# A change to a kernel

A Trainium2 kernel in raw Bass. Each change is traced through the code before it is run; then its result is given, and at the end why.

## The inputs

From the reference program:

~~~python
kernel_name = 'mk_xattn_seq_d1_seqx_r8_1af5b7'
_drawn_inputs = setup_inputs
def setup_inputs(seed: int=0):
    np.random.seed(seed)
    _w = jnp.asarray
    def _rec_inputs():
        import jax
        import jax.numpy as jnp
        _rk = jax.random.key(seed)
        x = -0.0002928 + 1 * jax.random.normal(jax.random.fold_in(_rk, 1), (16, 100, 128), jnp.float32)
        _lenS = 100 - jax.random.randint(jax.random.fold_in(_rk, 7), (16,), 0, max(1, 100 // 4) + 1, jnp.int32)
        _lenS2 = 1444 - jax.random.randint(jax.random.fold_in(_rk, 8), (16,), 0, max(1, 1444 // 4) + 1, jnp.int32)
        _ctx_1024P = jax.random.normal(jax.random.fold_in(_rk, 11), (16, 16, 128), jnp.float32)
        _ctx_1024c = jax.random.dirichlet(jax.random.fold_in(_rk, 511), 0.3 * jnp.ones((16,), jnp.float32), (16, 1444))
        _ctx_1024t = jnp.einsum('bsk,bkd->bsd', _ctx_1024c, _ctx_1024P)
        _ctx_1024t = _ctx_1024t * jax.lax.rsqrt(jnp.mean(jnp.square(_ctx_1024t)) + 1e-12) * 0.953939
        ctx_1024 = -1.39393e-06 + 0.999914 * (_ctx_1024t + 0.3 * jax.random.normal(jax.random.fold_in(_rk, 611), (16, 1444, 128), jnp.float32))
        return (x, ctx_1024)
    x, ctx_1024 = _rec_inputs()
    def _L0_xattn_setup():
        import jax, jax.numpy as jnp
        import numpy as np
        NUM_HEADS = 16
        NEG = jnp.float32(-2 ** 32 + 1)
        key = jax.random.key(seed)
        ks = jax.random.split(key, 6)
        B, S, D = (2, 256, 128)
        init = (2.0 / (D + D)) ** 0.5
        return {'queries': jax.random.normal(ks[0], (B, S, D), jnp.float32), 'keys': jax.random.normal(ks[1], (B, S, D), jnp.float32), 'values': jax.random.normal(ks[2], (B, S, D), jnp.float32), 'Wq': jax.random.normal(ks[3], (D, D), jnp.float32) * init, 'bq': jnp.zeros((D,), jnp.float32), 'Wk': jax.random.normal(ks[4], (D, D), jnp.float32) * init, 'bk': jnp.zeros((D,), jnp.float32), 'Wv': jax.random.normal(ks[5], (D, D), jnp.float32) * init, 'bv': jnp.zeros((D,), jnp.float32)}
    _L0_xattn_all = _L0_xattn_setup()
    _L0_xattn_in = {k: v for k, v in _L0_xattn_all.items() if k in ('Wq', 'bq', 'Wk', 'bk', 'Wv', 'bv')}
    del _L0_xattn_all
    return {'x': x, 'ctx_1024': ctx_1024, 'L0_xattn_Wq': _L0_xattn_in['Wq'], 'L0_xattn_bq': _L0_xattn_in['bq'], 'L0_xattn_Wk': _L0_xattn_in['Wk'], 'L0_xattn_bk': _L0_xattn_in['bk'], 'L0_xattn_Wv': _L0_xattn_in['Wv'], 'L0_xattn_bv': _L0_xattn_in['bv']}
def setup_inputs(seed=0):
    import zlib
    import numpy as np
    out = dict(_drawn_inputs(seed))
    spreads = {'L0_xattn_bq': (0.0, 0.8), 'L0_xattn_bk': (0.0, 2.0), 'L0_xattn_bv': (0.0, 0.1)}
    factors = {}
    for name, (base, spread) in spreads.items():
        noise = np.random.default_rng([zlib.crc32(name.encode()), seed]).standard_normal(out[name].shape)
        drawn = base * np.exp(spread * noise) if base else spread * noise
        out[name] = jnp.asarray(drawn.astype(out[name].dtype))
    for name, factor in factors.items():
        out[name] = (out[name] * factor).astype(out[name].dtype)
    return out
~~~

## The kernel

This version passes the check below. Parts that the changes do not touch are left out, as marked.

~~~python
from contextlib import ExitStack
import concourse.bass as bass
from concourse import mybir
F32 = mybir.dt.float32
F32R = mybir.dt.float32r
I32 = mybir.dt.int32
ALU = mybir.AluOpType
ACT = mybir.ActivationFunctionType
AX = mybir.AxisListType
P = 128
BANK = 512
SLOTS = 4
HEADS = 16
QUAD = 4
PAIR = 2
VCOLS = 32
TILE = 64
SCORE_SLOTS = 3
# ... lines 19 to 22 left out
WARM_UPS = 9
# ... lines 24 to 36 left out
):
    B, SQ, D = x.shape
    SK = ctxT.shape[2]
    DH = D // HEADS
    SCALE = 1.0 / DH ** 0.5
    KT = -(-SK // P)
    SKP = KT * P
    KTILE = -(-SK // KT)
    SKT = KT * KTILE
    QUADS = HEADS // QUAD
    PAIRS = HEADS // PAIR
    HALVES = 2
    HALF_PAIRS = PAIRS // HALVES
    HALF_QUADS = QUADS // HALVES
    UNITS = KT * HALVES
    TILES = P // TILE
    TILE_HEADS = QUAD // TILES
    TCOLS = TILE_HEADS * SQ
    QCOLS = QUAD * SQ
    PCOLS = PAIR * SQ
    VW = D + 1
    VGROUP = 3
    VGROUPS = KT // VGROUP
    KCHUNKS = SKP // BANK
    KPARTS = 4
    KCOLS = SK // KPARTS
    assert KPARTS * KCOLS == SK and KCHUNKS <= KPARTS
    QB = 4
    QGROUPS = B // QB
    assert D == P and DH * QUAD == 32 and VGROUP * VW <= BANK and HALF_PAIRS * VCOLS == P
    assert UNITS % SCORE_SLOTS == 0 and UNITS % PROB_SLOTS == 0 and B % 2 == 0 and B % QB == 0
    assert LEAD == SCORE_SLOTS and UNITS % LEAD == 0
    assert QB * SQ <= BANK and 2 * QB * SQ <= SK and QGROUPS <= QUADS and QCOLS <= BANK and HALVES * PCOLS <= BANK
# ... lines 70 to 88 stand in the diff
            return ctx.enter_context(nc.sbuf_tensor(name, shape, dt))
        def sem(name):
            return ctx.enter_context(nc.semaphore(name))
# ... lines 92 to 95 left out
        wv_sb = sb("wv_sb", [P, VW])
        bq_sb = sb("bq_sb", [P, 1])
        bk_sb = sb("bk_sb", [P, 1])
# ... lines 99 to 105 stand in the diff
        queryT = sb("queryT", [P, B * SQ])
        query_rep = sb("query_rep", [P, QUADS, B * SQ], F32R)
        query_bd = sb("query_bd", [P, 2, QUADS, TCOLS], F32R)
        k_raw = sb("k_raw", [P, SKP])
        k_cent = sb("k_cent", [P, SKP])
        k_high = sb("k_high", [P, SK], F32R)
        k_low = sb("k_low", [P, SK], F32R)
        k_parts = sb("k_parts", [P, 2, QUADS, SKT], F32R)
        k_chunk_max = sb("k_chunk_max", [P, KPARTS])
        k_max = sb("k_max", [P, B])
        late_high = sb("late_high", [P, QGROUPS - 1, QB * SQ], F32R)
        late_low = sb("late_low", [P, QGROUPS - 1, QB * SQ], F32R)
        v_biased = sb("v_biased", [P, VGROUPS, VGROUP, D])
        keep = sb("keep", [P, KT])
        values = sb("values", [P, 2, KT, PAIRS, VCOLS])
# ... lines 121 to 133 left out
        ones = sb("ones", [P, P])
# ... lines 135 to 150 left out
        q_high = k_parts[:, 1, 0, 0:QB * SQ]
        q_low = k_parts[:, 1, 1, 0:QB * SQ]
        psum = ctx.enter_context(nc.psum_tensor("psum", [P, SCORE_SLOTS * HALF_QUADS + 2, BANK], F32))
        scores_ps = psum[:, 0:SCORE_SLOTS * HALF_QUADS, :].rearrange("p (a b) c -> p a b c", b=HALF_QUADS)
        o_ps = psum[:, SCORE_SLOTS * HALF_QUADS, :]
        work_ps = psum[:, SCORE_SLOTS * HALF_QUADS + 1, :]
# ... lines 157 to 161 left out
        bq_loaded = sem("bq_loaded")
        bk_loaded = sem("bk_loaded")
        wk_loaded = sem("wk_loaded")
        wv_loaded = sem("wv_loaded")
        first_keys_loaded = [sem(f"first_keys_loaded{c}") for c in range(KCHUNKS)]
        key_loaded = [sem("even_keys_loaded"), sem("odd_keys_loaded")]
        pads_zeroed = sem("pads_zeroed")
# ... lines 169 to 172 left out
        values_zeroed = sem("values_zeroed")
        ident_ready = sem("ident_ready")
        mask_step = sem("mask_step")
        q_projected = sem("q_projected")
# ... lines 177 to 187 stand in the diff
        groups_made = sem("groups_made")
        mask_padded = sem("mask_padded")
        rows_grouped = sem("rows_grouped")
# ... lines 191 to 196 left out
        first_evacuated = sem("first_evacuated")
        work_filled = sem("work_filled")
        work_free = sem("work_free")
        k_max_ready = sem("k_max_ready")
        first_k_low = sem("first_k_low")
        k_high_ready = sem("k_high_ready")
        k_cent_ready = sem("k_cent_ready")
        k_low_ready = sem("k_low_ready")
# ... lines 205 to 214 left out
        den_masked = sem("den_masked")
        o_half_normed = sem("o_half_normed")
        out_ready = sem("out_ready")
# ... lines 218 to 225 stand in the diff
        g_x_loaded = sem("g_x_loaded")
        g_loaded = sem("g_loaded")
        g_projected = sem("g_projected")
# ... lines 229 to 258 left out
        def store_last(eng, half, pieces):
            eng.wait_ge(out_ready, B + half)
            for c in pieces:
                at = c * VCOLS
                eng.dma_start(by_spans(out, B - 1, c)[:, half], residual[at:at + SPAN, (B - 1) % 2, half]
                              ).then_inc(out_stored, 16)
        def pairs_loop(eng, first, last, body):
            with nc.Fori(0, (last - first) // 2, engines=[eng.engine], hint_back_edge=True) as i:
                for k in range(2):
                    body(first + k + 2 * i, (first + k) % 2)
        def general_path(eng, body, after=lambda: None):
            eng.wait_ge(path_chosen, 1)
            passed = eng.value_load(bounded[0:1, 0:1], min_val=0, max_val=B)
            with eng.If(passed < B):
                with nc.Fori(0, B, engines=[eng.engine]) as b:
                    body(b)
# ... lines 275 to 280 stand in the diff
            def load_keys(b, parity):
                sp.dma_start(keyT[:, parity, 0:SK], row(ctxT, b)).then_inc(key_loaded[parity], 16)
            def replicate(parity, source, slots, at=0):
                for s in slots:
                    sp.dma_start(k_parts[s:P:SLOTS, parity, :, at:SK].bitcast(F32),
                                 source[:, at:SK].bitcast(F32)).then_inc(k_replicated, 16)
            def spread_keys(b, parity):
                sp.wait_ge(k_high_ready, b + 1)
                replicate(parity, k_high, (0, 2))
                sp.wait_ge(k_low_ready, 2 * b + 1)
                replicate(parity, k_low, (1, 3))
            def load_residual(b, parity):
                for c in range(HALF_PAIRS):
                    at = c * VCOLS
                    sp.dma_start(residual[at:at + SPAN, parity], by_spans(x, b, c)
                                 ).then_inc(residual_loaded[parity], 16)
            def store(b, parity):
                sp.wait_ge(out_ready, b + 1)
                for c in range(HALF_PAIRS):
# ... lines 300 to 328 stand in the diff
            load_keys(3, 1)
            sp.wait_ge(scores_ready, UNITS)
            spread_keys(2, 0)
            for ready, source, slots in ((late_high_ready, late_high, (0, 1)), (late_split, late_low, (2, 3))):
                sp.wait_ge(ready, 1)
                for n in slots:
                    sp.dma_start(query_rep[n:P:SLOTS, :, QB * SQ:].bitcast(F32),
                                 source[:].rearrange("p g n -> p (g n)").bitcast(F32)).then_inc(late_replicated, 16)
            def batch(b, parity, load=True, spread=True):
                store(b - 1, 1 - parity)
                if load:
                    sp.wait_ge(work_filled, works_before(b) + VGROUPS)
                    load_keys(b + 3, 1 - parity)
                sp.wait_ge(out_stored, 16 * HALF_PAIRS * b)
                load_residual(b + 1, 1 - parity)
                if spread:
                    sp.wait_ge(scores_ready, UNITS * (b + 1))
# ... lines 346 to 352 left out
            sp.wait_ge(out_stored, 16 * HALF_PAIRS * (B + 1))
            def general(b):
                sp.dma_start(g_x, row(x, b)).then_inc(g_x_loaded, 16)
                sp.dma_start(keyT[:, 0, 0:SK], row(ctxT, b)).then_inc(g_loaded, 16)
                sp.wait_ge(g_out_made, b + 1)
                sp.dma_start(row(out, b), g_out).then_inc(g_stored, 16)
            general_path(sp, general, lambda: sp.wait_ge(g_stored, 16 * B))
        @block.gpsimd
        def _(pool):
            nc.gpsimd.memset(quad_base[:], 1.0).then_inc(base_step, 1)
            pool.wait_ge(base_step, 1)
            nc.gpsimd.affine_select(out=quad_base[:], in_=quad_base[:], compare_op=ALU.is_equal, fill=0.0, base=0,
                                    pattern=[[-1, QUADS], [-QUADS, 32]], channel_multiplier=1).then_inc(base_step, 1)
# ... lines 366 to 371 left out
            nc.gpsimd.memset(keyT[:, :, SK:SKP], 0.0).then_inc(pads_zeroed, 1)
            nc.gpsimd.memset(wv_sb[:, D:VW], 1.0).then_inc(pads_zeroed, 1)
# ... lines 374 to 378 left out
            nc.gpsimd.memset(values[:, 0, :, :, PAIR * DH + 1:], 0.0).then_inc(values_zeroed, 1)
            nc.gpsimd.memset(k_parts[:, :, :, SK:SKT].bitcast(F32), 0.0).then_inc(pads_zeroed, 1)
            nc.gpsimd.memset(residual[:], 0.0).then_inc(pads_zeroed, 1)
# ... lines 382 to 384 left out
            for g in range(QGROUPS):
                nc.gpsimd.memset(group_mask[g * VCOLS:(g + 1) * VCOLS, g:g + 1], 1.0).then_inc(groups_made, 1)
            pool.wait_ge(groups_made, 1 + QGROUPS)
            nc.gpsimd.memset(row_pick[:], 1.0).then_inc(rows_picked, 1)
            pool.wait_ge(rows_picked, 1)
            for c in range(HALF_PAIRS):
                rows = slice(c * VCOLS, (c + 1) * VCOLS)
                nc.gpsimd.affine_select(out=row_pick[rows], in_=row_pick[rows], compare_op=ALU.is_equal, fill=0.0,
                                        base=0, pattern=[[0, HALF_PAIRS], [-1, VCOLS]], channel_multiplier=1
                                        ).then_inc(rows_picked, 1)
# ... lines 395 to 410 stand in the diff
                    nc.scalar.activation(target, psum[:, Q_BANKS[g], 0:QB * SQ], ACT.Relu, bias=bq_sb[:]
                                         ).then_inc(q_relued, 1)
            act.wait_ge(ones_ready, 1)
            nc.scalar.activation(unused[:], ones[:, 0:1], ACT.Exp).then_inc(table_loaded, 1)
            act.wait_ge(first_keys_loaded[KCHUNKS - 1], 16)
            act.wait_ge(first_xT_loaded, 16)
            act.dma_start(xT_sb[:, QB * SQ:].rearrange("p (b q) -> p b q", q=SQ), xT[:, QB:, :]
# ... lines 418 to 433 stand in the diff
                    if not isinstance(b, int) or b > 0 or u >= PROB_SLOTS:
                        act.wait_ge(pv_done, UNITS * b + u + 1 - PROB_SLOTS)
# ... lines 436 to 444 stand in the diff
            store_last(act, 1, range(1, HALF_PAIRS, 2))
            def general(b):
                with nc.Fori(0, HEADS, engines=[act.engine]) as h:
                    n = b * HEADS + h
                    act.wait_ge(g_masked, 4 * n + 4)
                    nc.scalar.activation(g_scores[:, 0:SK], g_scores[:, 0:SK], ACT.Exp, bias=g_stat[:, 1:2],
# ... lines 451 to 453 left out
        def _(pe):
            def work(index):
                if not isinstance(index, int) or index > 0:
                    pe.wait_ge(work_free, index)
            def project_keys(bank, parity, at, to):
                for m in range(0, P, VCOLS):
                    mm = nc.tensor.matmul(bank[m:m + VCOLS, 0:to - at], wk_mixed[:, m:m + VCOLS],
                                          keyT[:, parity, at:to], start=True, stop=True)
                return mm
            def project_values(bank, parity, g, n):
                at = (g * VGROUP + n) * KTILE
                for m in range(0, KTILE, VCOLS):
                    end = min(m + VCOLS, KTILE)
                    mm = nc.tensor.matmul(bank[m:end, n * VW:(n + 1) * VW],
                                          keyT[:, parity, at + m:at + end], wv_sb[:], start=True, stop=True)
                return mm
            def prepare(b, parity, k, index):
# ... lines 471 to 473 left out
                if k < KPARTS:
                    mm = project_keys(work_ps, parity, k * KCOLS, (k + 1) * KCOLS)
                else:
                    for n in range(VGROUP):
                        mm = project_values(work_ps, parity, k - KPARTS, n)
# ... lines 479 to 485 stand in the diff
                mm.then_inc(work_filled, 1)
            def pick_rows(index):
                work(index)
                pe.wait_ge(rows_picked, 1 + HALF_PAIRS)
                pe.wait_ge(rows_grouped, 1)
                nc.tensor.matmul(work_ps[:, 0:SPANS * B], row_pick[:].rearrange("p c r -> p (c r)"),
                                 group_rows[:].rearrange("p g n -> p (g n)"), start=True, stop=True
                                 ).then_inc(work_filled, 1)
            def scores(b, parity, u):
# ... lines 495 to 503 stand in the diff
                    pe.wait_ge(qbd_ready, b)
                if not isinstance(b, int) or b > 0 or u >= SCORE_SLOTS:
                    pe.wait_ge(probs_ready, UNITS * b + u + 1 - SCORE_SLOTS)
                for n in range(HALF_QUADS):
                    t = half * HALF_QUADS + n
                    for j in range(TILES):
                        rows = slice(j * TILE, (j + 1) * TILE)
                        mm = nc.tensor.matmul(scores_ps[0:KTILE, u % SCORE_SLOTS, j, n * TCOLS:(n + 1) * TCOLS],
                                              k_parts[rows, parity, t, kt * KTILE:(kt + 1) * KTILE],
                                              query_bd[rows, parity, t, :], start=True, stop=True)
                mm.then_inc(scores_ready, 1)
            def value_products(b, parity, u):
# ... lines 516 to 523 stand in the diff
                    pe.wait_ge(v_ready, (KT + 1) * (b + 1))
                    pe.wait_ge(o_copied, b)
                if last and u == KT:
# ... lines 527 to 529 left out
                for c in range(HALF_PAIRS):
                    n, tile = divmod(c, TILES)
                    mm = nc.tensor.matmul(
                        spans[c * VCOLS:(c + 1) * VCOLS, half, :, :, 0:SPAN],
                        values[0:KTILE, parity, kt, half * HALF_PAIRS + c, :],
                        probs[0:KTILE, u % PROB_SLOTS, tile, n * PCOLS:(n + 1) * PCOLS].rearrange(
                            "p (j g r) -> p j g r", j=PAIR, r=SPAN),
                        start=(u == 0 or (last and kt == 0)), stop=(kt == KT - 1), skip_group_check=True)
                mm.then_inc(pv_done, 1)
# ... lines 539 to 547 left out
            def batch(b, parity, first=False, last=False, keys=True):
# ... lines 549 to 564 left out
                for cycle in range(CYCLES):
                    units = range(cycle * CYCLE, (cycle + 1) * CYCLE)
                    early = 0 if first and cycle == 0 else max(len(side[cycle]) - 1, 0)
# ... lines 568 to 575 left out
                    if last and cycle == 2:
                        count_batches()
                    for u in units:
# ... lines 579 to 585 stand in the diff
                pe.wait_ge(kept_counted, B)
                nc.tensor.matmul(work_ps[0:B, HEADS:HEADS + 1], kept_keys[0:KTILE], ones[0:KTILE, 0:1],
                                 start=True, stop=True).then_inc(checks_summed, 1)
            def count_batches():
                pe.wait_ge(check_step, 4)
                nc.tensor.matmul(work_ps[0:1, 0:1], batch_checks[:, 3:4], ones[0:B, 0:1],
                                 start=True, stop=True).then_inc(checks_summed, 1)
# ... lines 593 to 608 stand in the diff
                project_keys(psum[:, K_BANKS[c], :], 0, c * BANK, min((c + 1) * BANK, SK)).then_inc(first_projected, 1)
# ... lines 610 to 651 stand in the diff
            pairs_loop(pe, 1, B - 3, batch)
            batch(B - 3, (B - 3) % 2)
            batch(B - 2, (B - 2) % 2, keys=False)
            used = batch(B - 1, 1, last=True)
            def general(b):
                pe.wait_ge(g_loaded, 16 * (b + 1))
                for c in range(KCHUNKS):
                    nc.tensor.matmul(psum[:, c, :], wk_mixed[:], keyT[:, 0, c * BANK:(c + 1) * BANK],
                                     start=True, stop=True)
                    nc.tensor.matmul(psum[:, KCHUNKS + c, :], ones[:], keyT[:, 0, c * BANK:(c + 1) * BANK],
# ... lines 662 to 667 left out
                with nc.Fori(0, HEADS, engines=[pe.engine]) as h:
# ... lines 669 to 671 left out
                    for c in range(KCHUNKS):
                        mm = nc.tensor.matmul(psum[0:SQ, c, :], g_query, g_keys[:, c * BANK:(c + 1) * BANK],
                                              start=True, stop=True)
                    mm.then_inc(g_scored, 1)
                    pe.wait_ge(g_exped, n + 1)
                    for kt in range(KT):
                        c, m = divmod(kt, BANK // P)
                        mm = nc.tensor.transpose(psum[:, KCHUNKS + c, m * P:m * P + SQ],
                                                 g_scores[:, kt * P:(kt + 1) * P], ident[0:SQ, 0:SQ])
                    mm.then_inc(g_transposed, 1)
                    pe.wait_ge(g_copied, n + 1)
                    for kt in range(KT):
                        mm = nc.tensor.matmul(work_ps[0:SQ, 0:DH], g_probsT[:, kt, 0:SQ],
                                              g_values[:, kt, bass.ds(h * DH, DH)],
                                              start=(kt == 0), stop=(kt == KT - 1))
                    mm.then_inc(g_summed, 1)
            general_path(pe, general)
        @block.vector
        def _(dve):
            v = nc.vector
            def read_keys(b, c, index, before=True):
                step = KCOLS if before else BANK
                at, to = c * step, min((c + 1) * step, SK)
                filled, free, bank = (work_filled, work_free, work_ps) if before else \
                    (first_projected, first_evacuated, psum[:, K_BANKS[c], :])
                if c == 0 and before:
                    dve.wait_ge(k_high_ready, b)
                    dve.wait_ge(k_cent_ready, b)
                dve.wait_ge(filled, index + 1)
                v.tensor_scalar(k_raw[:, at:to], bank[:, 0:to - at], bk_sb[:], None,
                                ALU.add, ALU.max, accum_out=k_chunk_max[:, c:c + 1]).then_inc(free, 1)
            def of_batch(ap, b):
                return ap[:, b:b + 1] if isinstance(b, int) else ap[:, bass.ds(b, 1)]
            def max_keys(b, used, before=True):
                dve.wait_ge(work_free if before else first_evacuated, used)
                v.tensor_reduce(of_batch(k_max, b), k_chunk_max[:, 0:KPARTS if before else KCHUNKS],
                                AX.X, ALU.max).then_inc(k_max_ready, 1)
                dve.wait_ge(k_max_ready, 2 * b + 1)
# ... lines 710 to 717 stand in the diff
                                ).then_inc(done, 1)
            def bound_scores():
                v.tensor_reduce(q_max[:], queryT[:].rearrange("p (b q) -> p b q", b=B), AX.X, ALU.max
# ... lines 721 to 723 left out
                v.tensor_tensor(bound_terms[:], k_max[:], q_max[:], ALU.mult).then_inc(bound_made, 1)
            def read_values(b, g, index, before=True):
                filled, free, bank = (work_filled, work_free, work_ps) if before else \
                    (first_projected, first_evacuated, psum[:, V_BANKS[g], :])
                dve.wait_ge(filled, index + 1)
                work = bank[0:KTILE, 0:VGROUP * VW].rearrange("p (n w) -> p n w", w=VW)
                v.tensor_scalar(keep[0:KTILE, g * VGROUP:(g + 1) * VGROUP], work[:, :, D], 0.0, None, ALU.not_equal
                                ).then_inc(keep_ready, 1)
                v.tensor_tensor(v_biased[0:KTILE, g], work[:, :, 0:D],
                                bv_sb[0:KTILE].unsqueeze(1).to_broadcast([KTILE, VGROUP, D]), ALU.add
                                ).then_inc(free, 1)
            def mask_values(b, parity, g, index, before=True):
                dve.wait_ge(keep_ready, VGROUPS * b + g + 1)
                dve.wait_ge(work_free if before else first_evacuated, index + 1)
                for n in range(VGROUP):
                    kt = g * VGROUP + n
                    v.tensor_scalar(values[0:KTILE, parity, kt, :, 0:PAIR * DH],
                                    v_biased[0:KTILE, g, n].rearrange("p (a w) -> p a w", w=PAIR * DH),
                                    0.0, keep[0:KTILE, kt:kt + 1], ALU.max, ALU.mult).then_inc(v_ready, 1)
# ... lines 743 to 745 left out
            def finish_keep(b, parity):
                v.tensor_copy(values[0:KTILE, parity, :, :, PAIR * DH],
                              keep[0:KTILE].unsqueeze(2).to_broadcast([KTILE, KT, PAIRS])).then_inc(v_ready, 1)
                at = slice(b, b + 1) if isinstance(b, int) else bass.ds(b, 1)
                v.tensor_reduce(kept_keys[0:KTILE, at], keep[0:KTILE], AX.X, ALU.add).then_inc(kept_counted, 1)
            def spread_queries(b, parity):
                src = query_rep[:, :, b * SQ:(b + 1) * SQ] if isinstance(b, int) else \
                    query_rep[:, :, bass.ds(b * SQ, SQ)]
                for t in range(QUADS):
                    ins = v.tensor_tensor(
# ... lines 756 to 758 left out
                ins.then_inc(qbd_ready, 1)
            def turn_outputs(b):
                dve.wait_ge(pv_done, UNITS * (b + 1))
                v.transpose(turned[:].rearrange("p h j g w -> p (h j g w)"), o_ps).then_inc(o_copied, 1)
            def finish_outputs(b, parity):
                at = slice(b, b + 1) if isinstance(b, int) else bass.ds(b, 1)
                dve.wait_ge(o_copied, b + 1)
                v.tensor_scalar(inv_den[:], turned[:, :, :, :, PAIR * DH], DEN_FLOOR, None, ALU.max).then_inc(den_read, 1)
# ... lines 767 to 770 left out
                v.tensor_tensor(i, i, row_mask[:, :, at].rearrange("p g a -> p (g a)").unsqueeze(1).to_broadcast(
                    [P, HALVES * PAIR, SPANS]), ALU.mult).then_inc(den_masked, 1)
# ... lines 773 to 779 left out
                v.tensor_tensor(residual[:, parity], residual[:, parity], o_norm[:], ALU.add).then_inc(out_ready, 1)
            def finish_last(half):
                b, parity = B - 1, (B - 1) % 2
                bank = o_last if half else o_spans
                dve.wait_ge(pv_done, UNITS * b + (half + 1) * KT)
                v.transpose(turned[:, half].rearrange("p j g w -> p (j g w)"),
                            bank[:, half].rearrange("p j g r -> p (j g r)")).then_inc(o_copied, 1)
                dve.wait_ge(o_copied, b + half + 1)
                den = inv_den[:, half]
                v.tensor_scalar(den, turned[:, half, :, :, PAIR * DH], DEN_FLOOR, None, ALU.max).then_inc(den_read, 1)
# ... lines 790 to 803 left out
            def split_keys(b, used):
                max_keys(b, used)
                turn_outputs(b - 2)
                dve.wait_ge(k_replicated, 16 * SLOTS * b)
                center_keys(k_high, b, k_high_ready)
                center_keys(k_cent, b, k_cent_ready)
            def finish_keys(b, part):
                if part == 0:
                    dve.wait_ge(k_high_ready, b + 1)
                    dve.wait_ge(k_cent_ready, b + 1)
                    low_keys(k_low_ready, slice(0, SK // 2))
# ... lines 815 to 821 stand in the diff
                    if c == 0:
                        turn_mask()
                    elif c == 1:
# ... lines 825 to 831 stand in the diff
                center_keys(k_cent, 1, k_cent_ready)
                dve.wait_ge(values_zeroed, 2)
                mask_values(1, 1, 0, used)
                finish_keys(1, 0)
                read_values(1, 1, used + 1)
# ... lines 837 to 841 left out
                used = used + VGROUPS
                read_keys(2, 0, used)
                dve.wait_ge(mask_step, 1 + QUAD)
                dve.wait_ge(q_replicated, 16 * SLOTS)
# ... lines 846 to 853 left out
            def batch(b, parity, last=False, keys=True):
# ... lines 855 to 864 left out
                if not isinstance(b, int) or b + 1 >= QB:
                    dve.wait_ge(late_replicated, 16 * SLOTS)
# ... lines 867 to 877 left out
            def mask_queries(index):
                dve.wait_ge(work_filled, index + 1)
                v.tensor_scalar(flat_mask[:, :, :, 0:SPAN],
                                work_ps[:, 0:QB * SQ].rearrange("p (b g r) -> p b g r", g=SPANS, r=SPAN), 0.0, None,
                                ALU.not_equal).then_inc(work_free, 1)
            def turn_mask():
# ... lines 884 to 888 left out
                dve.wait_ge(groups_made, 1 + QGROUPS)
# ... lines 890 to 892 left out
            def read_rows(index):
                dve.wait_ge(work_filled, index + 1)
                v.tensor_copy(row_mask[:], work_ps[:, 0:SPANS * B].rearrange("p (b g) -> p g b", g=SPANS)
                              ).then_inc(work_free, 1)
            def low_first_queries(at):
                v.tensor_tensor(q_low[:, at], queryT[:, at], q_high[:, at].bitcast(F32), ALU.subtract
                                ).then_inc(q_split, 1)
            def high_queries():
                dve.wait_ge(q_relued, 1 + QGROUPS)
                v.tensor_copy(late_high[:].rearrange("p g n -> p (g n)"), queryT[:, QB * SQ:]
                              ).then_inc(late_high_ready, 1)
            def low_late_queries():
                dve.wait_ge(late_high_ready, 1)
                v.tensor_tensor(late_low[:].rearrange("p g n -> p (g n)"), queryT[:, QB * SQ:],
# ... lines 907 to 930 stand in the diff
                if c == 0:
# ... lines 932 to 949 stand in the diff
            for g in range(VGROUPS):
                mask_values(0, 0, g, KCHUNKS + g, False)
            low_first_queries(slice(SQ, QB * SQ))
# ... lines 953 to 960 left out
            v.tensor_reduce(batch_checks[:, 0:1], work_ps[0:B, 0:HEADS], AX.X, ALU.max).then_inc(check_step, 1)
# ... lines 962 to 970 left out
            v.tensor_copy(bounded[:], work_ps[0:1, 0:1]).then_inc(path_chosen, 1)
# ... lines 972 to 975 left out
            def general(b):
                at = bass.ds(b, 1)
                dve.wait_ge(g_projected, KCHUNKS * (b + 1))
# ... lines 979 to 983 left out
                v.tensor_scalar(g_mask, g_keep[:], -1.0, NEG, ALU.add, ALU.mult).then_inc(g_keys_made, 1)
                dve.wait_ge(g_values_projected, KT * (b + 1))
                for c in range(KCHUNKS):
                    n = BANK // P
                    ins = v.tensor_tensor(g_values[:, c * n:(c + 1) * n, :],
                                          psum[:, c, :].rearrange("p (n w) -> p n w", w=D),
                                          bv_sb[:].unsqueeze(1).to_broadcast([P, n, D]), ALU.add)
                ins.then_inc(g_prepared, 1)
                dve.wait_ge(g_prepared, 2 * b + 1)
                v.tensor_scalar(g_values, g_values, 0.0, None, ALU.max).then_inc(g_prepared, 1)
                with nc.Fori(0, HEADS, engines=[dve.engine]) as h:
# ... lines 995 to 1003 left out
                    v.tensor_tensor(g_scores, g_scores, g_mask[0:SQ], ALU.add).then_inc(g_masked, 1)
                    dve.wait_ge(g_masked, 4 * n + 2)
                    v.tensor_reduce(g_stat[:, 0:1], g_scores[:, 0:SK], AX.X, ALU.max).then_inc(g_masked, 1)
# ... lines 1007 to 1012 left out
                    for c in range(KCHUNKS):
                        m = BANK // P
                        ins = v.tensor_copy(g_probsT[:, c * m:(c + 1) * m, 0:SQ],
                                            psum[:, KCHUNKS + c, :].rearrange("p (n q) -> p n q", q=P)[:, :, 0:SQ])
                    ins.then_inc(g_copied, 1)
# ... lines 1018 to 1023 left out
                v.tensor_reduce(g_row[:], g_x, AX.X, ALU.add).then_inc(g_row_step, 1)
# ... lines 1025 to 1027 left out
                v.scalar_tensor_tensor(out=g_out, in0=g_out, scalar=g_row[:],
                                       in1=g_x,
                                       op0=ALU.mult, op1=ALU.add).then_inc(g_out_made, 1)
# ... lines 1031 to 1055 left out
~~~

## The check

Each version is built for the chip and then run in the instruction-level simulator with its race detector on. The run must end, and the outputs must be finite and agree with the reference within bounds. A version can fail by a data race, a semaphore race, a deadlock, NaN or inf, wrong values, a read of memory that it has not written, or a refusal by the build. The simulator fills memory that was never written with NaN and refuses most reads of bytes that still belong to an earlier tile.

## Change 1, to the kernel above

~~~diff
--- before.py
+++ after.py
@@ -70,19 +70,15 @@
     SPANS = 4
     SPAN = SQ // SPANS
     assert SPANS * SPAN == SQ and SPAN <= 32 and HALVES * PAIR * SPANS * 32 == BANK and VCOLS == 32
-    EARLY_UNITS = VGROUPS // HALF_QUADS
     CYCLE = LEAD
     CYCLES = UNITS // CYCLE
-    Q_BANKS = (3, 6, 7, 6)
+    Q_BANKS = (3, 0, 1, 2)
     K_BANKS = (0, 1, 2)
-    V_BANKS = (0, 1, 2, 3)
-    Q_SPREAD_BANK = 4
-    K_SPREAD_BANKS = (4, 5, 6, 7)
+    V_BANKS = (6, 7, 4, 5)
     assert SLOTS * DH == 32 and TILES in (1, HALF_QUADS) and HALF_QUADS * QCOLS == HALF_PAIRS * PCOLS
-    BY_COPY = BANK // KTILE * KTILE
-    LATE_QUERIES = {1: (1,), 2: (2, 3)}
-    COPY_UNITS = BANK // KTILE * HALVES
-    Q_HIGH, Q_LOW, K_HIGH, K_LOW = range(4)
+    FIRST_TILES = 4
+    FIRST_COLS = FIRST_TILES * KTILE
+    FIRST_UNITS = FIRST_TILES * HALVES
     ctx = ExitStack()
     with ctx:
         def sb(name, shape, dt=F32):
@@ -99,7 +95,6 @@
         bv_sb = sb("bv_sb", [P, D])
         ident = sb("ident", [P, P])
         blockmask = sb("blockmask", [P, TILE_HEADS])
-        selectors = sb("selectors", [P, QUADS, 4, 32, SLOTS], F32R)
         quad_base = sb("quad_base", [P, QUADS, 32])
         unused = sb("unused", [P, 1])
         keyT = sb("keyT", [P, 2, SKP])
@@ -177,11 +172,11 @@
         q_relued = sem("q_relued")
         q_split = sem("q_split")
         base_step = sem("base_step")
-        selectors_made = sem("selectors_made")
-        first_q_selected = sem("first_q_selected")
+        first_q_replicated = sem("first_q_replicated")
         first_q_spread = sem("first_q_spread")
-        first_k_selected = sem("first_k_selected")
-        first_k_spread = sem("first_k_spread")
+        first_k_replicated = sem("first_k_replicated")
+        first_k_high = sem("first_k_high")
+        first_k_cent = sem("first_k_cent")
         q_replicated = sem("q_replicated")
         rows_picked = sem("rows_picked")
         mask_turned = sem("mask_turned")
@@ -218,8 +213,7 @@
         out_stored = sem("out_stored")
         bound_made = sem("bound_made")
         kept_counted = sem("kept_counted")
-        selectors_zeroed = sem("selectors_zeroed")
-        selectors_ready = sem("selectors_ready")
+        heads_summed = sem("heads_summed")
         checks_summed = sem("checks_summed")
         check_step = sem("check_step")
         path_chosen = sem("path_chosen")
@@ -275,6 +269,15 @@
                 after()
         def row(ap, b):
             return ap[b] if isinstance(b, int) else ap[bass.ds(b, 1)].rearrange("a p n -> (a p) n")
+        def replicate_first_keys(eng, source, slot):
+            eng.dma_start(k_parts[slot:P:SLOTS, 0, :, 0:FIRST_COLS].bitcast(F32),
+                          source[:, 0:FIRST_COLS].bitcast(F32)).then_inc(first_k_replicated, 16)
+        def replicate_first_queries(eng, source, slot):
+            eng.dma_start(query_rep[slot:P:SLOTS, :, 0:SQ].bitcast(F32), source[:, 0:SQ].bitcast(F32)
+                          ).then_inc(first_q_replicated, 16)
+        def load_first_keys(eng, c):
+            end = min((c + 1) * BANK, SK)
+            eng.dma_start(keyT[:, 0, c * BANK:end], ctxT[0][:, c * BANK:end]).then_inc(first_keys_loaded[c], 16)
         block = ctx.enter_context(nc.Block())
         @block.sync
         def _(sp):
@@ -300,29 +303,34 @@
                     at = c * VCOLS
                     sp.dma_start(by_spans(out, b, c), residual[at:at + SPAN, parity]).then_inc(out_stored, 16)
             sp.dma_start(wk_sb[:], Wk).then_inc(wk_loaded, 16)
-            for c in range(KCHUNKS):
-                end = min((c + 1) * BANK, SK)
-                sp.dma_start(keyT[:, 0, c * BANK:end], ctxT[0][:, c * BANK:end]
-                             ).then_inc(first_keys_loaded[c], 16)
+            load_first_keys(sp, 0)
+            load_first_keys(sp, 2)
             sp.dma_start(wv_sb[:, 0:D], Wv).then_inc(wv_loaded, 16)
             sp.dma_start(bv_sb[:], bv.to_broadcast([P, D])).then_inc(wv_loaded, 16)
-            sp.wait_ge(first_keys_loaded[KCHUNKS - 1], 16)
+            sp.wait_ge(first_k_high, 1)
+            replicate_first_keys(sp, k_high, 0)
+            replicate_first_keys(sp, k_high, 2)
+            sp.wait_ge(first_k_low, 1)
+            replicate_first_keys(sp, k_low, 1)
+            sp.wait_ge(q_split, 1)
+            for n in (2, 3):
+                replicate_first_queries(sp, q_low, n)
             load_keys(1, 1)
             sp.wait_ge(k_high_ready, 1)
-            replicate(0, k_high, (0, 2), BY_COPY)
+            replicate(0, k_high, (0, 2), FIRST_COLS)
             sp.wait_ge(k_low_ready, 1)
-            replicate(0, k_low, (1, 3), BY_COPY)
+            replicate(0, k_low, (1, 3), FIRST_COLS)
             sp.wait_ge(pads_zeroed, 4)
             load_residual(0, 0)
             load_residual(1, 1)
             for ready, count, source, slots in ((q_relued, 2, q_high, (0, 1)), (q_split, 2, q_low, (2, 3))):
                 sp.wait_ge(ready, count)
                 for n in slots:
-                    sp.dma_start(query_rep[n:P:SLOTS, :, 0:QB * SQ].bitcast(F32),
-                                 source.bitcast(F32)).then_inc(q_replicated, 16)
+                    sp.dma_start(query_rep[n:P:SLOTS, :, SQ:QB * SQ].bitcast(F32),
+                                 source[:, SQ:].bitcast(F32)).then_inc(q_replicated, 16)
             sp.wait_ge(first_evacuated, KCHUNKS + VGROUPS)
             load_keys(2, 0)
-            sp.wait_ge(first_q_selected, 1)
+            sp.wait_ge(first_q_replicated, 16 * SLOTS)
             sp.wait_ge(q_replicated, 16 * SLOTS)
             spread_keys(1, 1)
             sp.wait_ge(work_filled, SUMS + KPARTS + VGROUPS)
@@ -395,16 +403,18 @@
             pool.wait_ge(rows_picked, 1 + HALF_PAIRS)
             pool.wait_ge(first_evacuated, KCHUNKS + VGROUPS)
             pool.wait_ge(work_filled, SUMS)
+            pool.wait_ge(q_projected, QGROUPS)
             nc.gpsimd.memset(values[:, 1, :, :, PAIR * DH + 1:], 0.0).then_inc(values_zeroed, 1)
         @block.scalar
         def _(act):
             act.dma_start(bk_sb[:], bk.rearrange("(t i) o -> i t o", t=QUADS), allow_slow_non_contiguous=True
                           ).then_inc(bk_loaded, 16)
-            act.dma_start(bq_sb[:], bq.rearrange("(t i) o -> i t o", t=QUADS), allow_slow_non_contiguous=True
-                          ).then_inc(bq_loaded, 16)
+            load_first_keys(act, 1)
             act.dma_start(wq_sb[:], Wq).then_inc(wq_loaded, 16)
             act.dma_start(xT_sb[:, 0:QB * SQ].rearrange("p (b q) -> p b q", b=QB), xT[:, 0:QB, :]
                           ).then_inc(first_xT_loaded, 16)
+            act.dma_start(bq_sb[:], bq.rearrange("(t i) o -> i t o", t=QUADS), allow_slow_non_contiguous=True
+                          ).then_inc(bq_loaded, 16)
             def relu_queries(g):
                 act.wait_ge(q_projected, g + 1)
                 for target in (queryT[:, g * QB * SQ:(g + 1) * QB * SQ], q_high)[0:2 if g == 0 else 1]:
@@ -418,16 +428,19 @@
                           ).then_inc(xT_loaded, 16)
             act.wait_ge(bq_loaded, 16)
             relu_queries(0)
-            act.wait_ge(first_q_selected, 1)
+            act.wait_ge(q_relued, 2)
+            for n in (0, 1):
+                replicate_first_queries(act, q_high, n)
+            act.wait_ge(first_k_low, 1)
+            replicate_first_keys(act, k_low, 3)
+            relu_queries(1)
+            relu_queries(2)
+            act.wait_ge(first_q_replicated, 16 * SLOTS)
             act.wait_ge(mask_step, 1 + QUAD)
             for h in range(TILE_HEADS):
-                nc.scalar.activation(query_bd[:, 0, :, h * SQ:(h + 1) * SQ],
-                                     psum[:, Q_SPREAD_BANK, 0:QUADS * SQ].rearrange("p (t q) -> p t q", q=SQ),
+                nc.scalar.activation(query_bd[:, 0, :, h * SQ:(h + 1) * SQ], query_rep[:, :, 0:SQ].bitcast(F32),
                                      ACT.Copy, scale=blockmask[:, h:h + 1]).then_inc(first_q_spread, 1)
-            for t in range(QUADS):
-                act.wait_ge(first_k_selected, t + 1)
-                nc.scalar.activation(k_parts[:, 0, t, 0:BY_COPY], psum[:, K_SPREAD_BANKS[t], 0:BY_COPY],
-                                     ACT.Copy).then_inc(first_k_spread, 1)
+            relu_queries(3)
             def batch(b, parity):
                 for u in range(UNITS):
                     act.wait_ge(scores_ready, UNITS * b + u + 1)
@@ -436,9 +449,6 @@
                     nc.scalar.activation(probs[0:KTILE, u % PROB_SLOTS],
                                          scores_ps[0:KTILE, u % SCORE_SLOTS, :, 0:QCOLS],
                                          ACT.Exp, scale=SCALE).then_inc(probs_ready, 1)
-                    if isinstance(b, int) and b == 0 and u in LATE_QUERIES:
-                        for g in LATE_QUERIES[u]:
-                            relu_queries(g)
             batch(0, 0)
             pairs_loop(act, 1, B - 1, batch)
             batch(B - 1, 1)
@@ -479,7 +489,7 @@
                 mm.then_inc(work_filled, 1)
             def sum_queries(index):
                 work(index)
-                pe.wait_ge(q_relued, QGROUPS)
+                pe.wait_ge(first_evacuated, KCHUNKS + 2)
                 for g in range(QGROUPS):
                     mm = nc.tensor.matmul(work_ps[g * VCOLS:(g + 1) * VCOLS, 0:QB * SQ], ones[:, 0:VCOLS],
                                           xT_sb[:, g * QB * SQ:(g + 1) * QB * SQ], start=True, stop=True)
@@ -495,9 +505,9 @@
                 kt, half = unit_of(b, u)
                 if isinstance(b, int) and b == 0:
                     if u == 0:
-                        pe.wait_ge(first_k_spread, QUADS)
+                        pe.wait_ge(first_k_replicated, 16 * SLOTS)
                         pe.wait_ge(first_q_spread, TILE_HEADS)
-                    elif u == COPY_UNITS:
+                    elif u == FIRST_UNITS:
                         pe.wait_ge(k_replicated, 16 * SLOTS)
                 elif u == 0:
                     pe.wait_ge(k_replicated, 16 * SLOTS * (b + 1))
@@ -516,8 +526,6 @@
                 kt, half = unit_of(b, u)
                 last = isinstance(b, int) and b == B - 1
                 if isinstance(b, int) and b == 0:
-                    if u == 0:
-                        pe.wait_ge(q_relued, 1 + QGROUPS)
                     if half == 0:
                         pe.wait_ge(v_ready, 1 + kt + 1)
                 elif u == 0:
@@ -579,7 +587,7 @@
                         value_products(b, parity, u)
                 return used
             def check_batches(used):
-                pe.wait_ge(selectors_ready, 1)
+                pe.wait_ge(heads_summed, 1)
                 work(used)
                 pe.wait_ge(bound_made, 1)
                 nc.tensor.matmul(work_ps[0:B, 0:HEADS], bound_terms[:], head_sum[:], start=True, stop=True)
@@ -593,16 +601,11 @@
             def project_queries(g):
                 nc.tensor.matmul(psum[:, Q_BANKS[g], 0:QB * SQ], wq_mixed[:], xT_sb[:, g * QB * SQ:(g + 1) * QB * SQ],
                                  start=True, stop=True).then_inc(q_projected, 1)
-            def first_scores(u):
-                if u < EARLY_UNITS:
-                    pe.wait_ge(first_evacuated, KCHUNKS + (u + 1) * HALF_QUADS)
-                scores(0, 0, u)
-            def select(bank, t, high, low, high_kind, low_kind):
-                nc.tensor.matmul(bank, selectors[:, t, high_kind], high, start=True, stop=False)
-                return nc.tensor.matmul(bank, selectors[:, t, low_kind], low, start=False, stop=True)
             pe.wait_ge(ones_ready, 1)
-            for _ in range(WARM_UPS):
-                nc.tensor.matmul(psum[:, Q_SPREAD_BANK, 0:P], ones[:], ones[:], start=True, stop=True)
+            for n in range(WARM_UPS):
+                bank, part = divmod(n % (2 * BANK // P), BANK // P)
+                nc.tensor.matmul((o_ps, work_ps)[bank][:, part * P:(part + 1) * P], ones[:], ones[:],
+                                 start=True, stop=True)
             pe.wait_ge(wk_permuted, 1)
             for c in range(KCHUNKS):
                 pe.wait_ge(first_keys_loaded[c], 16)
@@ -610,42 +613,24 @@
             pe.wait_ge(wq_permuted, 1)
             pe.wait_ge(first_xT_loaded, 16)
             project_queries(0)
-            def first_values(g):
-                if g < KCHUNKS:
-                    pe.wait_ge(first_evacuated, g + 1)
-                else:
-                    pe.wait_ge(q_relued, 2)
+            pe.wait_ge(wv_loaded, 32)
+            pe.wait_ge(pads_zeroed, 2)
+            for g in range(VGROUPS):
                 for n in range(VGROUP):
                     mm = project_values(psum[:, V_BANKS[g], :], 0, g, n)
                 mm.then_inc(first_projected, 1)
-            def select_keys():
-                pe.wait_ge(first_k_low, 1)
-                pe.wait_ge(first_q_spread, TILE_HEADS)
-                for t in range(QUADS):
-                    select(psum[:, K_SPREAD_BANKS[t], :], t, k_high[:, 0:BANK], k_low[:, 0:BANK],
-                           K_HIGH, K_LOW).then_inc(first_k_selected, 1)
-            pe.wait_ge(wv_loaded, 32)
-            pe.wait_ge(pads_zeroed, 2)
-            first_values(0)
-            first_values(1)
-            pe.wait_ge(selectors_made, 1)
-            pe.wait_ge(q_split, 1)
-            for t in range(QUADS):
-                mm = select(psum[:, Q_SPREAD_BANK, t * SQ:(t + 1) * SQ], t, q_high[:, 0:SQ], q_low[:, 0:SQ],
-                            Q_HIGH, Q_LOW)
-            mm.then_inc(first_q_selected, 1)
-            select_keys()
-            first_values(2)
-            first_scores(0)
-            first_values(3)
-            first_scores(1)
             pe.wait_ge(xT_loaded, 16)
+            pe.wait_ge(first_evacuated, KCHUNKS)
             project_queries(1)
-            first_scores(2)
             project_queries(2)
-            pe.wait_ge(q_relued, QGROUPS - 1)
+            sum_queries(0)
             project_queries(3)
-            sum_queries(0)
+            pe.wait_ge(q_relued, QGROUPS)
+            scores(0, 0, 0)
+            pe.wait_ge(q_relued, 1 + QGROUPS)
+            scores(0, 0, 1)
+            pe.wait_ge(first_evacuated, KCHUNKS + VGROUPS)
+            scores(0, 0, 2)
             pe.wait_ge(pads_zeroed, 3)
             pe.wait_ge(ident_ready, 2)
             batch(0, 0, first=True)
@@ -710,8 +695,8 @@
                 v.tensor_scalar(of_batch(k_max, b), of_batch(k_max, b), 0.0, None, ALU.max
                                 ).then_inc(k_max_ready, 1)
                 dve.wait_ge(k_max_ready, 2 * b + 2)
-            def center_keys(target, b, done):
-                v.tensor_scalar(target[:, 0:SK], k_raw[:, 0:SK], 0.0, of_batch(k_max, b), ALU.max, ALU.subtract
+            def center_keys(target, b, done, at=slice(0, SK)):
+                v.tensor_scalar(target[:, at], k_raw[:, at], 0.0, of_batch(k_max, b), ALU.max, ALU.subtract
                                 ).then_inc(done, 1)
             def low_keys(done, at=slice(0, SK)):
                 v.tensor_tensor(k_low[:, at], k_cent[:, at], k_high[:, at].bitcast(F32), ALU.subtract
@@ -815,7 +800,6 @@
                 else:
                     low_keys(k_low_ready, slice(SK // 2, SK))
             def first_batch():
-                mask_queries(0)
                 used = SUMS
                 for c in range(KPARTS):
                     read_keys(1, c, used + c)
@@ -825,7 +809,7 @@
                         high_queries()
                 used = used + KPARTS
                 max_keys(1, used)
-                dve.wait_ge(first_k_selected, QUADS)
+                dve.wait_ge(first_k_replicated, 16 * SLOTS)
                 dve.wait_ge(k_replicated, 16 * SLOTS)
                 center_keys(k_high, 1, k_high_ready)
                 read_values(1, 0, used)
@@ -907,24 +891,16 @@
                                 late_high[:].rearrange("p g n -> p (g n)").bitcast(F32), ALU.subtract
                                 ).then_inc(late_split, 1)
             def sum_heads():
-                dve.wait_ge(selectors_made, 1)
+                dve.wait_ge(base_step, 2)
                 v.tensor_reduce(head_sum[:].rearrange("p (t j) -> p t j", t=QUADS),
-                                selectors[:, :, Q_HIGH, :, 0].bitcast(F32).rearrange("p t (j d) -> p t j d", d=DH),
-                                AX.X, ALU.add).then_inc(selectors_ready, 1)
+                                quad_base[:].rearrange("p t (j d) -> p t j d", d=DH),
+                                AX.X, ALU.add).then_inc(heads_summed, 1)
             def mix_columns(target, source, done):
                 v.tensor_copy(target[:].rearrange("d (i t) -> d i t", t=QUADS),
                               source[:].rearrange("d (t i) -> d i t", t=QUADS)).then_inc(done, 1)
             v.memset(ones[:], 1.0).then_inc(ones_ready, 1)
-            v.memset(selectors[:].bitcast(F32), 0.0).then_inc(selectors_zeroed, 1)
-            dve.wait_ge(base_step, 2)
-            dve.wait_ge(selectors_zeroed, 1)
             dve.wait_ge(wk_loaded, 16)
             mix_columns(wk_mixed, wk_sb, wk_permuted)
-            for kind, copies in ((Q_HIGH, slice(0, 2)), (Q_LOW, slice(2, 4)),
-                                 (K_HIGH, slice(0, SLOTS, 2)), (K_LOW, slice(1, SLOTS, 2))):
-                ins = v.tensor_copy(selectors[:, :, kind, :, copies],
-                                    quad_base[:].unsqueeze(3).to_broadcast([P, QUADS, 32, 2]))
-            ins.then_inc(selectors_made, 1)
             dve.wait_ge(bk_loaded, 16)
             for c in range(KCHUNKS):
                 read_keys(0, c, c, False)
@@ -932,18 +908,25 @@
                     dve.wait_ge(wq_loaded, 16)
                     mix_columns(wq_mixed, wq_sb, wq_permuted)
             max_keys(0, KCHUNKS, False)
-            center_keys(k_high, 0, k_high_ready)
+            first, rest = slice(0, FIRST_COLS), slice(FIRST_COLS, SK)
+            center_keys(k_high, 0, first_k_high, first)
+            center_keys(k_cent, 0, first_k_cent, first)
+            dve.wait_ge(first_k_high, 1)
+            dve.wait_ge(first_k_cent, 1)
+            low_keys(first_k_low, first)
             dve.wait_ge(q_relued, 2)
             low_first_queries(slice(0, SQ))
-            center_keys(k_cent, 0, k_cent_ready)
+            center_keys(k_high, 0, k_high_ready, rest)
+            center_keys(k_cent, 0, k_cent_ready, rest)
+            dve.wait_ge(wv_loaded, 32)
+            read_values(0, 0, KCHUNKS, False)
+            read_values(0, 1, KCHUNKS + 1, False)
             dve.wait_ge(k_high_ready, 1)
             dve.wait_ge(k_cent_ready, 1)
-            low_keys(first_k_low, slice(0, BANK))
-            dve.wait_ge(wv_loaded, 32)
-            for g in range(VGROUPS):
-                read_values(0, g, KCHUNKS + g, False)
-                if g == 1:
-                    low_keys(k_low_ready, slice(BANK, SK))
+            low_keys(k_low_ready, rest)
+            read_values(0, 2, KCHUNKS + 2, False)
+            read_values(0, 3, KCHUNKS + 3, False)
+            mask_queries(0)
             dve.wait_ge(values_zeroed, 1)
             dve.wait_ge(keep_ready, VGROUPS)
             finish_keep(0, 0)
~~~

### Trace

1. Hunks in order.
 - Constants: `Q_BANKS = (3, 0, 1, 2)`, `V_BANKS = (6, 7, 4, 5)`. The spread banks and selector constants go. `FIRST_COLS`, `FIRST_UNITS` arrive.
 - SBUF: `selectors` goes.
 - Semaphores: `first_q_replicated`, `first_k_replicated`, `first_k_high`, `first_k_cent`, `heads_summed` replace the selector ones.
 - Helpers: three DMA helpers for first keys, first queries and key chunks.
 - Sync: chunks 0 and 2 loaded here. First replication by DMA comes before `load_keys(1, 1)`, and the query copy starts at `SQ`.
 - Pool: an added `q_projected` wait before `values[:, 1]` is zeroed.
 - Scalar: chunk 1 load, DMAs, relus moved, `query_bd` fed from `query_rep`, no `k_parts` copy.
 - PE: `sum_queries` waits on `first_evacuated`, `scores` waits change, a `q_relued` wait leaves `value_products`, warm-ups move to banks 6 and 7, and the prologue is reordered.
 - Vector: split `center_keys`, `mask_queries(0)` moved, `sum_heads` reads `quad_base`.

2. Sizes. SK=1444, KT=12, KTILE=121, SKT=1452, UNITS=24, QB*SQ=400. FIRST_COLS=484 and FIRST_UNITS=8. The removed `BY_COPY` was 512//121*121=484 and `COPY_UNITS` was 8, so the split point is unchanged. Score slots use banks 0-1, 2-3 and 4-5; `o_ps` is bank 6 and `work_ps` bank 7. SBUF use falls.

3. Can PE overwrite a bank that is still being read? Warm-ups write 6 and 7, with n=8 wrapping to bank 6 part 0; nobody reads them. Key chunks go to 0, 1, 2 and query group 0 to 3. Value groups then go to 6, 7, 4, 5, touched before only by PE itself. Writes from PE land in issue order per the Trainium skill's PSUM page, so V0 and V1 follow the warm-ups safely. `project_queries(1)` into bank 0 follows `pe.wait_ge(first_evacuated, KCHUNKS)`, meaning three key reads are complete; bank 1 for group 2 and bank 2 for group 3 are covered by the same line.

4. Bank 7: V1 is read by `read_values(0, 1, ...)`, whose second instruction raises `first_evacuated` to 5. `sum_queries` waits `KCHUNKS + 2` = 5. The keep read of the same bank is earlier on the strict-FIFO Vector queue. `mask_queries(0)` then reads bank 7 after `work_filled` 1, and the next PE user calls `work(index)` with `work_free`. No overlap.

5. First scores. `q_relued` counts 2 for group 0, then 3, 4, 5. Unit 0 writes banks 0 and 1 (groups 1, 2) after `q_relued` >= 4. Unit 1 writes 2 and 3 (groups 3, 0) after 5. Unit 2 writes 4 and 5 (V2, V3) after `first_evacuated` 7. Every bank has its reader finished; Scalar reading bank 2 for group 3 can overlap unit 0 only in different banks. The deleted `q_relued` wait in `value_products` guarded bank 6 when it held queries. Bank 6 now held V0, covered by the 7 wait before batch 0.

6. Is there a wait cycle? PE projects keys, needing Vector's `wk_permuted`; Vector reads chunk 0, then mixes wq; PE projects group 0. Scalar relus group 0 (`q_relued` 2) and issues the high-query copies. Vector goes `first_k_high`, `first_k_cent`, `first_k_low`, then waits `q_relued` 2, then raises `q_split` 1. Sync waits `first_k_high`, `first_k_low`, `q_split` in the same order. Scalar's `first_k_low` wait depends on no later Scalar work. PE's value groups need only `wv_loaded` and `pads_zeroed` 2.

7. Continuing: Scalar relus 1 and 2 after PE passes `first_evacuated` 3. It waits `first_q_replicated` 64, which needs Sync's two low copies (after `q_split` 1) and its own two. PE's group 3 needs `first_evacuated` 5, from Vector's read of V1, which follows only `q_relued` 2 and `wv_loaded`. `relu_queries(3)` then gives 5. Vector's `mask_queries(0)` needs `sum_queries`, issued before PE waits for relu 4. Pool's `q_projected` 4 is reached before PE enters batch 0, and `values_zeroed` 2 is needed only later in `first_batch`. The order closes without a cycle.

8. Counting semaphores fed from two queues: `first_k_replicated` gets three DMAs from Sync and one from Scalar, 64 in total. `first_q_replicated` gets two and two, 64. Every wait asks for the full 64, and the Trainium skill's DMA page says only the full increment means landed data; no partial value is waited on. `k_replicated` still receives four DMAs for batch 0. `k_high_ready` and `k_cent_ready` get one each for batch 0, `k_low_ready` one, so `2 * b + 1` = 3 for batch 1 still holds with two later halves.

9. Key data. Could a copy read unfinished halves? `replicate_first_keys(sp, k_high, 0)` follows `first_k_high`, and the low copies follow `first_k_low`. Vector's low subtraction waits on both new semaphores first, satisfying the same-engine read-after-write rule. The `rest` writes touch columns 484 to 1443 and cannot disturb copies of 0 to 483. The batch 1 overwrite of `k_high` waits both `first_k_replicated` 64 and `k_replicated` 64. `read_keys(1, 0)` waits `k_high_ready` 1 and `k_cent_ready` 1 before replacing `k_raw`; the earlier column pieces were completed before.

10. Layout. Mixed weights give row 4i+t. The destination `k_parts[slot:P:SLOTS, 0, :, 0:484]` is 32 by 4 by 484 in order i, t, matching 128 rows by 484. High keys go to slots 0, 2 and low to 1, 3; high queries to 0, 1 and low to 2, 3, so all four products appear. Unit 8 starts at kt 4, column 484, and waits `k_replicated` 64.

11. Queries. `q_high` and `q_low` live in `k_parts[:, 1]`. `spread_keys(1, 1)` overwrites them after `first_q_replicated` 64 and `q_replicated` 64. `query_rep` columns 0:100 and 100:400 are disjoint DMAs. Scalar's spread reads 0:100 as F32 after 64 landed, and writes F32R with the mask as `scale`, which is a legal pointer operand.

12. `sum_queries` now precedes group 3, so `work_filled` no longer proves `xT_sb` finished with. The added `pool.wait_ge(q_projected, QGROUPS)` restores that for `values[:, 1]`. Whether the two alias is in left-out lines. `xT_loaded` precedes both PE uses.

13. `sum_heads` reads `quad_base` after `base_step` 2, the count the affine select reaches. Values are the 0/1 pattern the selector copy carried, with j=4, d=8. Pool lines after it are partly left out; no printed line rewrites `quad_base`. `heads_summed` replaces `selectors_ready` at its printed wait.

14. `mask_queries(0)` is removed from `first_batch` and added once before it, so `work_free` reaches 1 in the same index order. Its `flat_mask` allocation is left out; `turn_mask` still comes later. Key chunk 1 on Scalar signals its own semaphore, which PE waits on separately.

15. Forecast: no fault is met on the printed lines. The riskiest new access is the unit 0 score write into banks 0 and 1 that just held query groups, closed by `pe.wait_ge(q_relued, QGROUPS)`, with bank 7 closed by `pe.wait_ge(first_evacuated, KCHUNKS + 2)`. Residual doubt lies in left-out aliases. The version should pass.

Verdict before the run: it passes the check (chance of passing: 87 in 100).

### Result

The version passed the check. It also gave the right result on a Trainium2 chip.

## Why change 1 passed

A near version failed with a data race:

~~~text
RaceCondition: Single-core race (core 0)
WRITE(values) without proper synchronization with prior op READ(values) which is PE instruction #77, but this WRITE is only synchronized with PE instructions through #76.
Prior Instruction I-960 :  PE Matmult out=[dt.float32@psum_set+1024:[[4096, 128], [1, 400]]] in=[dt.float32@values_set+4272:[[6144, 128], [1, 400]], dt.float32@wq_mixed_set:[[128, 128], [1, 128]]] start_tensor_calc=True stop_tensor_calc=True tile_size=(128, 128) tile_position=(0, 0)  update:S[q_projected]++1
Current Instruction I-382 :  PL Memset wait:S[work_filled]>=1 out=[dt.float32@values_set+3089:[[6144, 128], [32, 96], [1, 15]]] mode=Const constant=0  update:S[values_zeroed]++1
~~~

From that version to this one:

~~~diff
--- before.py
+++ after.py
@@ -76,5 +76,4 @@
     K_BANKS = (0, 1, 2)
     V_BANKS = (6, 7, 4, 5)
-    WARM_BANK = 5
     assert SLOTS * DH == 32 and TILES in (1, HALF_QUADS) and HALF_QUADS * QCOLS == HALF_PAIRS * PCOLS
     FIRST_TILES = 4
@@ -405,4 +404,5 @@
             pool.wait_ge(first_evacuated, KCHUNKS + VGROUPS)
             pool.wait_ge(work_filled, SUMS)
+            pool.wait_ge(q_projected, QGROUPS)
             nc.gpsimd.memset(values[:, 1, :, :, PAIR * DH + 1:], 0.0).then_inc(values_zeroed, 1)
         @block.scalar
@@ -603,6 +603,8 @@
                                  start=True, stop=True).then_inc(q_projected, 1)
             pe.wait_ge(ones_ready, 1)
-            for _ in range(WARM_UPS):
-                nc.tensor.matmul(psum[:, WARM_BANK, 0:P], ones[:], ones[:], start=True, stop=True)
+            for n in range(WARM_UPS):
+                bank, part = divmod(n % (2 * BANK // P), BANK // P)
+                nc.tensor.matmul((o_ps, work_ps)[bank][:, part * P:(part + 1) * P], ones[:], ones[:],
+                                 start=True, stop=True)
             pe.wait_ge(wk_permuted, 1)
             for c in range(KCHUNKS):
~~~

The easiest place to break was the Pool engine's `nc.gpsimd.memset(values[:, 1, :, :, PAIR * DH + 1:], 0.0)`. The near version's message places the input of a projection, 400 columns, at `values_set+4272`, inside `values`. `values[:, 1]` starts at 12*8*32 = 3072, and 4272 - 3072 = 1200 = 3*400, so this is group 3 of `xT_sb`. Its output at `psum_set+1024` is bank 2, which is `Q_BANKS[3]`. That input and the memset's strided range at 3089 fall on the same bytes.

In the kernel before the change, `project_queries(3)` stood ahead of `sum_queries(0)`. The Trainium skill's TensorE page says matmuls complete in program order, so `pool.wait_ge(work_filled, SUMS)` covered every read of `xT_sb`. The change moves `sum_queries(0)` ahead, so that wait stops at PE instruction #76 (likely the last matmul of the sum), while #77 still reads. That is the race the message reports.

This version adds `pool.wait_ge(q_projected, QGROUPS)`. With B = 16 and QB = 4, QGROUPS is 4, and each projection adds one, so the memset follows all four. The `work_filled` wait still covers the reads by the sum. The rule, that the overwrite needs a wait covering the last read, comes from the message. The warm-up lines also differ from the near version, but its message does not involve them.

The trace in hindsight. Step 12 decided it: it saw that `work_filled` no longer covers the last use of `xT_sb` and that the added wait restores this. It left the alias open; the near run's address settles it.

Step 12's "`xT_loaded` precedes both PE uses" holds for the two that it names, the sum and group 3. It is not true of every PE read of `xT_sb`: `project_queries(0)` comes before that wait and relies on `first_xT_loaded`.

Step 7 is false in "follows only `q_relued` 2 and `wv_loaded`": `read_values` also waits for `first_projected` at 5. PE raises that before `sum_queries(0)`, so no cycle results.

Step 15 named the unit 0 score write as riskiest, not the memset. Steps 12 and 14 touched left-out allocations.

To carry over. When a matmul is moved past the one whose semaphore releases a buffer, check whether a wait still covers the buffer's last reader, including readers through an aliased name, before an engine overwrites it.
